# A change to a kernel

A Trainium2 kernel in raw Bass. Each change is traced through the code before it is run; then its result is given, and at the end why.

## The inputs

From the reference program:

~~~python
kernel_name = 'mk_decoder_postln_d2_seqx_r8_7eb2ee'
~~~

The reference program's inputs, by name, type and shape:

~~~text
x: float32 [8, 128, 256]
ctx_2048: float32 [8, 128, 256]
mask_Bx1xSxS_fk0: float32 [8, 1, 128, 128]
L0_attn_w_qkv: float32 [3072, 256]
L0_attn_w_out: float32 [256, 2048]
L0_attn_q_norm_w: float32 [64]
L0_attn_k_norm_w: float32 [64]
L0_xattn_Wq: float32 [256, 256]
L0_xattn_Wk: float32 [256, 256]
L0_xattn_Wv: float32 [256, 256]
L0_xattn_Wo: float32 [256, 256]
L0_xattn_gate: float32 [1, 32, 1, 1]
L0_ffn_gate_w: float32 [16, 256]
L0_ffn_w_gate: float32 [16, 176, 256]
L0_ffn_w_up: float32 [16, 176, 256]
L0_ffn_w_down: float32 [16, 256, 176]
L1_attn_W_qkv: float32 [768, 256]
L1_attn_b_qkv: float32 [768]
L1_attn_W_out: float32 [256, 256]
L1_attn_b_out: float32 [256]
L1_xattn_Wq: float32 [256, 256]
L1_xattn_bq: float32 [256]
L1_xattn_Wkv: float32 [256, 512]
L1_xattn_bkv: float32 [512]
L1_xattn_Wp: float32 [256, 256]
L1_xattn_bp: float32 [256]
L1_ffn_gate_w: float32 [256, 768]
L1_ffn_up_w: float32 [256, 768]
L1_ffn_down_w: float32 [768, 256]
L1_ffn_gate_scale: float32 [768]
L1_ffn_up_scale: float32 [768]
L1_ffn_down_scale: float32 [256]
~~~

## The kernel

This version passes the check below. Parts that the changes do not touch are left out, as marked.

~~~python
from contextlib import ExitStack
import numpy as np
import concourse.bass as bass
from concourse import mybir
F32 = mybir.dt.float32
BF16 = mybir.dt.bfloat16
FP8 = mybir.dt.float8e4
U32 = mybir.dt.uint32
I16 = mybir.dt.int16
FP16 = mybir.dt.float16
ALU = mybir.AluOpType
ACT = mybir.ActivationFunctionType
X = mybir.AxisListType.X
REDUCE_ABSMAX = bass.bass_isa.ReduceOp.absmax
P = 128
TILES = 8
D = 256
KD = D // P
# ... lines 19 to 27 left out
STK = 64
# ... lines 29 to 34 left out
HB0 = [sum(HB[:j]) for j in range(len(HB))]
RING = 16 * P
XB = 3
# ... lines 38 to 44 stand in the diff
    def __init__(self, keys):
        self.at = {key: n for n, key in enumerate(keys)}
        self.count = len(keys)
        assert len(self.at) == self.count
    def done(self, tile, key):
        return self.at[key] + 1
MIXED = [("x", 0), ("a", 0), ("x", 1), ("a", 1), ("x", 2), ("a", 2), ("x", 3), ("a", 3), ("x", 4), ("x", 5), ("x", 6),
         ("x", 7)]
LAST = TILES - 1
# ... lines 54 to 61 left out
AFTER = {0: [("x1",)], 1: [("qkx",)], 2: [("vx",)], 3: [("k",), ("qk",)],
         4: [("h", 0)], 5: [("q0",), ("d", 0)], 6: [("q1",), ("h", 1)], 7: [("kT",), ("d", 1)],
         8: [("q2",), ("h", 2), ("qT", 0)], 9: [("d", 2)], 10: [("q3",), ("h", 3), ("qT", 1)], 11: [("d", 3)],
# ... lines 65 to 69 left out
PROJ = ["k", "q0", "q1", "q2", "q3", "v"]
OWN, NEXT_BUT_ONE = ("h", "d"), ("k", "q0", "q1", "q2", "q3", "v", "kT", "qT", "r", "s")
def mixed(b):
    return b < LAST
def beside_expert(b, e, table):
    return [(what, *j) for what, *j in table.get(e, [])
# ... lines 76 to 81 left out
OPENING_PROJECTIONS = [("k", 0), ("q0", 0), ("v", 0), ("q1", 0), ("ck", 0), ("cv", 0), ("q2", 0), ("q3", 0), ("k", 1),
                       ("q0", 1), ("q1", 1), ("k2", 0), ("v2", 0), ("q2", 1), ("qkx", 0), ("q3", 1), ("vx", 0),
# ... lines 84 to 136 left out
GROUPS0 = [group for b in range(-1, TILES) for group in phase(b)]
G0 = Order(GROUPS0)
LANES, XINS = 2, 3
# ... lines 140 to 146 stand in the diff
X5_TURN, X5_FIRST, X5_REST, X5_SECOND, X5_LAST = 0, 1, 3, 4, 6
SCALE2, BIAS5 = 8, 2
HT = TILES // 2
# ... lines 150 to 156 stand in the diff
        keys += [("p", None if s is None else G1 * s + g) for g in (2, 3)] + [("qk1", p)]
# ... lines 158 to 164 stand in the diff
    keys += [("down", t) for t in range(HT)]
    return [(key, n) for key, n in keys if n is not None]
# ... lines 167 to 174 stand in the diff
    return 4 * (4 * (g // 4) + i) + g % 4
def head1(g, i):
    return 4 * i + g
# ... lines 178 to 180 left out
    at, end = e * F, (e + 1) * F
    edges = [at] + [n for n in range(RING, EF, RING) if at < n < end] + [end]
    return list(zip(edges[:-1], edges[1:]))
class Layer:
    def __init__(self, sem, name, transposes, projections):
        self.t, self.p = transposes, projections
        self.proj = sem(f"proj{name}")
# ... lines 188 to 193 left out
        self.shifted = sem(f"shifted{name}")
# ... lines 195 to 197 left out
class Norms:
    def __init__(self, sem, name, res, stats, mean_var, rstd):
# ... lines 200 to 202 left out
        self.x_ready = sem(f"x_ready{name}")
class Lane:
    def __init__(self, sem, i, xinT, qk_pad, qkT, v_wide, att, attT, x4T, q2, stack, max2, x6):
# ... lines 206 to 208 left out
        self.att, self.attT, self.x4T, self.q2, self.stack, self.max2 = att, attT, x4T, q2, stack, max2
        self.x6 = x6
        self.stored = sem(f"stored_lane{i}")
def decoder(nc, a, mid, keys_dram, values_dram, out, debug=6):
    ctx = ExitStack()
    with ctx:
# ... lines 215 to 232 left out
            def take(self, *dims, dt=F32):
                n = int(np.prod(dims)) // (1 if dt is F32 else 2)
                v = self.ap[:, self.at:self.at + n]
                self.at += n
                if dt is not F32:
                    v = v.bitcast(dt)
                if len(dims) == 1:
                    return v
                names = "abc"[:len(dims)]
                return v.rearrange(f"p ({' '.join(names)}) -> p {' '.join(names)}",
                                   **{c: d for c, d in zip(names[:-1], dims)})
        over = Region(w_qkv0[:].rearrange("p a b -> p (a b)"))
        w_qkv1 = over.take(KD, 3 * D)
        w_out1 = over.take(KD, D)
        w_q2 = over.take(KD, D)
        w_p2 = over.take(KD, D)
        b_qkv1 = over.take(3 * D)
        b_out1, b_q2, b_p2, s_down1 = (over.take(D) for _ in range(4))
# ... lines 251 to 267 left out
        x4s = over.take(TILES, D)
        stackTs = over.take(TILES, 8 * P, dt=BF16)
        q2ss = over.take(TILES, 4, H1)
        rest = over
        ident = sb("ident", [P, P])
        ident_b = sb("ident_b", [P, P], BF16)
# ... lines 274 to 287 left out
        kf, kq, r1, r2 = (over.take(D) for _ in range(4))
# ... lines 289 to 333 left out
        att = sb("att", [P, D])
        attT = sb("attT", [P, KD, P])
# ... lines 336 to 343 left out
        stack = big[:, 1536:1536 + H1 * STK // 2].bitcast(BF16).rearrange("p (h d) -> p h d", h=H1)
        ps_s = ps("ps_s", [P, 2, 512])
        ps_o = ps("ps_o", [P, 2, 512])
        ps_t = ps("ps_t", [P, 2, 512])
        ps_p = ps("ps_p", [P, 2, 512])
        def score_bank(at):
            if at < KV0:
                return ps_s[:, at % 2, :]
            return (ps_p if at // 2 % 2 else ps_s)[:, at % 2, :]
        ps_e = [ps_s[:, 0, :], ps_s[:, 1, :], ps_o[:, 1, :]]
        ps_d = ps_o[:, 0, :]
        def sliding_bank(t, g):
            return ps_o[:, 1 if t else g % 2, :]
        def out0_bank(t):
            return ps_o[:, 1, 0:D] if t else ps_s[:, 0, 0:D]
        def q_place(t, j):
            return (second_q if t == 1 else big)[:, 512 * j:512 * (j + 1)]
# ... lines 361 to 369 stand in the diff
            return hT[:, k % 6, :] if k < HB0[6] else probsT[:, 0, (k - HB0[6]) * P:(k - HB0[6] + 1) * P]
        def hT_batch(j):
            k = HB0[j] % 6
# ... lines 373 to 414 left out
        L0, L1 = Layer(sem, "0", T0, P0), Layer(sem, "1", T1, P1)
        N0 = Norms(sem, "0", res, stats, mean_var, rstd)
        taken1 = sem("taken1")
        q2_ready = sem("q2_ready")
# ... lines 419 to 421 left out
        exp2 = sem("exp2")
# ... lines 423 to 454 left out
        lanes = [
            Lane(sem, 0, xinT=xinT[:], qk_pad=pads(big[:, 0:2 * H1 * PAD]), qkT=bigT[:, 0:8, :],
                 v_wide=rest.take(nv1), att=att[:], attT=attT[:], x4T=xaT[:], q2=rest.take(D), stack=stack,
                 max2=rest.take(2, H1), x6=xc[:]),
            Lane(sem, 1, xinT=outs.take(KD, P), qk_pad=pads(v_all[:, 0:2 * H1 * PAD]),
                 qkT=bigT[:, 8:16, :], v_wide=rest.take(nv1), att=dups.take(D), attT=dups.take(KD, P),
                 x4T=outs.take(KD, P), q2=rest.take(D), stack=stack_of(keys.take(H1 * STK // 2)),
# ... lines 462 to 470 left out
        swapped += [free.take(8 * P, dt=BF16) for _ in range(5, TILES)]
        tts, gs = squares, probs[:, 0:2, :]
        N4, N5, N6 = (Norms(sem, f"_{n}", *zip(*((r, rest.take(6), rest.take(2), rest.take(1)) for r in pair)))
                      for n, pair in ((4, (res[:], dups.take(D))), (5, (xa[:], dups.take(D))),
                                      (6, (free.take(D), free.take(D)))))
        assert nv1 >= (H1 - 1) * (HD1 + 1) + WIDE
        for used in (rest, freed, outs, keys, dups, free, *homes):
            assert used.at <= used.ap.shape[-1]
        xins = [xin[:], flat(ctxT[:]), xin2]
        ld_mid = [sem(f"ld_mid{i}") for i in range(XINS)]
        def lane_of(t):
            return lanes[t % LANES]
# ... lines 483 to 500 left out
        def _(sp):
# ... lines 502 to 515 left out
            sp.wait_ge(L0.proj, P0.done(0, ("q3", 0)))
# ... lines 517 to 534 left out
            for b in range(-1, TILES):
# ... lines 536 to 542 left out
                if m < TILES:
                    sp.wait_ge(N0.x_ready, NORMS0.done(0, ("x1", n)))
                    sp.dma_start(xin[:], a["x"][m]).then_inc(ld_xin, 16)
                if n == LAST:
# ... lines 547 to 549 left out
                    for t, src in ((w_qkv1, two("wT_qkv1")), (b_qkv1, row("L1_attn_b_qkv", 3 * D)),
                                   (w_out1, two("wT_out1")), (w_q2, two("L1_xattn_Wq")), (w_p2, two("L1_xattn_Wp")),
                                   (b_out1, row("L1_attn_b_out", D)), (b_q2, row("L1_xattn_bq", D)),
# ... lines 553 to 565 left out
                if m + 1 < TILES:
                    sp.wait_ge(L0.proj, P0.done(0, ("v", m)))
# ... lines 568 to 575 left out
                if 0 <= b < LAST:
                    sp.wait_ge(N0.x_ready, NORMS0.done(0, ("x3", b)))
                    sp.dma_start(mid[b], xc[:]).then_inc(mid_stored, 16)
            def load_mid(t):
                sp.dma_start(xins[t % XINS], mid[t]).then_inc(ld_mid[t % XINS], 16)
# ... lines 581 to 586 left out
            sp.wait_ge(N0.x_ready, TILES * 3)
# ... lines 588 to 599 left out
            for t in range(XINS, TILES):
                sp.wait_ge(N4.x_ready, t - XINS + 1)
                load_mid(t)
            def swap_halves(t):
                sp.wait_ge(L1.trans_taken, L1.t.done(0, ("qs", t)))
                sp.dma_start(swapped[t][STK:P], stackTs[0:STK, t]).then_inc(ld_swapped[t], 16)
                sp.dma_start(swapped[t][0:STK], stackTs[STK:P, t]).then_inc(ld_swapped[t], 16)
            sp.wait_ge(L1.proj, L1.p.done(0, ("v1", LAST)))
            for t in range(3):
# ... lines 609 to 619 stand in the diff
                        sp.wait_ge(out2, t * (H1 - 1) + h + 1)
                    else:
                        sp.wait_ge(L1.proj, L1.p.done(0, ("av", t)))
                sp.dma_start(n2T[:, u % TURNS].rearrange("p (a b) -> p a b", a=TILES), n2[:, u % TURNS].bitcast(BF16),
                             transpose=True).then_inc(turned2[u % TURNS], 16)
            for lane in lanes:
                sp.sem_inc(lane.stored, 16)
            for t in range(TILES):
                sp.wait_ge(N6.x_ready, t + 1)
                sp.dma_start(out[t], lane_of(t).x6).then_inc(lane_of(t).stored, 16)
            for lane in lanes:
                sp.wait_ge(lane.stored, 16 * TILES // LANES + 16)
        @block.gpsimd
        def _(pool):
# ... lines 634 to 660 left out
                    nc.gpsimd.partition_all_reduce(v_recip, v_scale[:], P, REDUCE_ABSMAX).then_inc(c_amax, 1)
                power(("x3", b))
            def power1(N, t):
# ... lines 664 to 670 stand in the diff
                nc.gpsimd.tensor_tensor(att2(n), att2(n), v_scale[:], ALU.mult).then_inc(heads_2, 1)
            def bias5(n):
                pool.wait_ge(N4.x_ready, n + 1)
                pool.wait_ge(L1.trans_taken, L1.t.done(0, ("x4", n)))
                nc.gpsimd.tensor_tensor(x4s[:, n], x4s[:, n], b_p2, ALU.add).then_inc(biased5, 1)
            for u in range(TILES * H1):
                t, h = u // H1, u % H1
                q2s, max2 = q2ss[:, t], lane_of(t).max2
# ... lines 679 to 684 stand in the diff
                    scale2(t - 1)
                if 1 <= t <= LAST and h == AGGR5:
                    power1(N5, t - 1)
            scale2(LAST)
            power1(N5, LAST)
            for t in range(TILES):
                power1(N6, t)
        @block.scalar
        def _(act):
# ... lines 694 to 701 left out
            def evac(L, key, dst, n=512):
                act.wait_ge(L.trans, L.t.done(0, key))
                src = ps_t[:, L.t.at[key] % 2, 0:n]
                nc.scalar.activation(dst, src.bitcast(BF16) if dst.dtype == BF16 else src, ACT.Copy)\
                    .then_inc(L.trans_taken, 1)
            def sums_evac(b, n):
# ... lines 708 to 710 left out
                nc.scalar.activation(oT[:, n % 2, :], ps_o[:, 0, :], ACT.Copy).then_inc(oT_ready, 1)
# ... lines 712 to 719 left out
            def heads_phase(b):
                groups, sets = phase(b), set_steps(b)
                for s in range(len(groups) + 2):
# ... lines 723 to 734 left out
                    if s < len(groups):
                        at = G0.at[groups[s]]
                        act.wait_ge(L0.shifted, at + 1)
# ... lines 738 to 741 left out
            def square(t, c):
                key = (PROJ[c], t)
                act.wait_ge(L0.proj, P0.done(0, key))
                if t or c >= 2:
                    act.wait_ge(msq, t * 5 + c - 1)
                nc.scalar.activation(squares[:, (t * 5 + c) % 2, :], ps_p[:, P0.at[key] % 2, :], ACT.Square)\
# ... lines 748 to 763 left out
            def exp_pair(pair):
                for g in (2 * pair, 2 * pair + 1):
                    act.wait_ge(L0.shifted, g + 1)
# ... lines 767 to 774 left out
            def beside_experts(b):
# ... lines 776 to 779 left out
                evac(L0, ("ox", b), flat(attT[:]), D)
# ... lines 781 to 784 left out
                nc.scalar.activation(router[:, 1, 0:E], ps_p[:, P0.at["logits", b] % 2, 0:E], ACT.Exp,
# ... lines 786 to 853 left out
            def turned(key, n, dst, w=512):
                evac(L1, (key, n), dst if len(dst.shape) == 2 else flat(dst), w)
            def exps(s, pair):
                for G in (G1 * s + 2 * pair, G1 * s + 2 * pair + 1):
                    act.wait_ge(L1.shifted, G + 1)
                    nc.scalar.activation(probs[:, G % 4, :], probs[:, G % 4, :], ACT.Exp, scale=HD1 ** -0.5)\
                        .then_inc(L1.exped, 1)
            def probs_turned(s, pair):
                for G in (G1 * s + 2 * pair, G1 * s + 2 * pair + 1):
                    if G >= 2:
                        act.wait_ge(L1.summed, G - 1)
                    turned("p", G, probsT[:, G % 2, :])
            for i in range(STEPS_A):
                p, s, q, r = at_a(i)
                if p is not None:
                    turned("x3", p, lane_of(p).xinT, D)
                if q is not None:
                    turned("o1", q, lane_of(q).attT, D)
                if r is not None:
                    turned("qs", r, stackTs[:, r])
# ... lines 874 to 876 left out
                if q is not None:
                    turned("x4", q, lane_of(q).x4T, D)
                if s is not None:
                    exps(s, 1)
                if p is not None:
                    turned("qk0", p, lane_of(p).qkT[:, 0:4, :])
                if s is not None:
                    probs_turned(s, 1)
                if p is not None:
                    turned("qk1", p, lane_of(p).qkT[:, 4:8, :])
            def oq_take(n):
                act.wait_ge(oq_turned, n + 1)
                nc.scalar.activation(flat(lane_of(n).attT), tile_bank(n), ACT.Copy).then_inc(oq_taken, 1)
            def x5_first(n):
                act.wait_ge(x5_turned, n + 1)
                nc.scalar.activation(x5p[:, 0, :, n * P:(n + 1) * P], turned_tile(n), ACT.Copy).then_inc(first5, 1)
# ... lines 893 to 900 stand in the diff
                q2s = q2ss[:, t]
                nc.scalar.activation(n2[:, u % TURNS], flat(shared_scores(u)[:]),
                                     ACT.Exp, scale=q2s[:, 0, h:h + 1], bias=lane_of(t).max2[:, 1, h:h + 1],
                                     accum_out=q2s[:, 3, h:h + 1]).then_inc(exp2, 1)
# ... lines 905 to 930 left out
        def _(dve):
# ... lines 932 to 939 left out
            step(nc.vector.tensor_copy(ident_b[:], ident[:]))
# ... lines 941 to 957 left out
            def bank(L, key, w=512):
                return ps_p[:, L.p.at[key] % 2, 0:w]
            def norm_start(key, src, psum=None):
# ... lines 961 to 964 left out
                else:
                    ready, taken, at = L0.proj, L0.proj_taken, P0.done(0, key)
                dve.wait_ge(ready, at)
                nc.vector.tensor_tensor(res, bank(L0, key, D) if psum is None else psum, src[:], ALU.add)\
# ... lines 969 to 975 left out
            def norm_end(norm, dst):
                dve.wait_ge(N0.rstd_ready, NORMS0.done(0, norm))
                nc.vector.tensor_scalar(dst[:], N0.res[:], N0.mean_var[:, 0:1], N0.rstd[:], ALU.subtract, ALU.mult)\
                    .then_inc(N0.x_ready, 1)
# ... lines 980 to 986 left out
            def group_step(groups, s):
# ... lines 988 to 990 left out
                if now:
# ... lines 992 to 994 left out
                    if is_masked(now):
                        if at >= 4:
                            dve.wait_ge(L0.trans, T0.done(0, ("p", *GROUPS0[at - 4])))
                        nc.vector.tensor_tensor(p, scores_of(at), mask_in[:].unsqueeze(1).broadcast_to([P, GH, P]),
                                                ALU.add).then_inc(L0.masked, 1)
                if ahead:
# ... lines 1001 to 1005 left out
                    nc.vector.tensor_tensor(q, q if is_masked(ahead) else scores_of(last),
                                            row_max[:, last % 4, :].unsqueeze(2).broadcast_to([P, GH, P]),
                                            ALU.subtract).then_inc(L0.shifted, 1)
# ... lines 1009 to 1054 left out
            def take(key, dst, n):
                dve.wait_ge(L0.proj, P0.done(0, key))
                nc.vector.tensor_copy(dst, heads(bank(L0, key, n * dst.shape[-1]), n)).then_inc(L0.proj_taken, 1)
# ... lines 1058 to 1093 left out
            def rotate_x(n):
                hh = HDX // 2
                dve.wait_ge(L0.proj, P0.done(0, ("qkx", n)))
                if not n:
                    dve.wait_ge(normed, 5 + 4)
                src = bank(L0, ("qkx", n)).rearrange("p (s h d) -> p s h d", s=2, h=HX)
                t1 = ropes[:, 0, :].rearrange("p (s h d) -> p s h d", s=2, h=HX)
                t2 = ropes[:, 1, :].rearrange("p (s h d) -> p s h d", s=2, h=HX)
                for s in range(2):
                    nc.vector.tensor_tensor(t1[:, s], src[:, s], rope_x[:, 0, s, :].unsqueeze(1)
                                            .broadcast_to([P, HX, HDX]), ALU.mult)
                    nc.vector.tensor_tensor(t2[:, s, :, 0:hh], src[:, s, :, hh:HDX], rope_x[:, 1, s, 0:hh].unsqueeze(1)
                                            .broadcast_to([P, HX, hh]), ALU.mult)
                    ins = nc.vector.tensor_tensor(t2[:, s, :, hh:HDX], src[:, s, :, 0:hh], rope_x[:, 1, s, hh:HDX]
                                                  .unsqueeze(1).broadcast_to([P, HX, hh]), ALU.mult)
# ... lines 1109 to 1112 left out
            def context_bias(n, what):
                dve.wait_ge(ld_kv2, 16 * 2)
                if what == "kf":
                    dve.wait_ge(L0.proj, P0.done(0, ("k2", n)))
                    nc.vector.tensor_tensor(kf, bank(L0, ("k2", n), D), b_kv2[:, 0:D], ALU.add)\
                        .then_inc(L0.proj_taken, 1)
                else:
                    dve.wait_ge(L0.proj, P0.done(0, ("v2", n)))
                    dve.wait_ge(values_stored, n * 16 + 16)
                    nc.vector.tensor_tensor(value_tile, bank(L0, ("v2", n), D), b_kv2[:, D:2 * D], ALU.add)\
                        .then_inc(L0.proj_taken, 1)
            def route(b):
                dve.wait_ge(L0.proj, P0.done(0, ("logits", b)))
                lg = bank(L0, ("logits", b), E)
# ... lines 1127 to 1140 left out
            def per_head(i):
                return key_scale[:, i, :].unsqueeze(2).broadcast_to([P, H1, HD1])
# ... lines 1143 to 1171 left out
            def round_fp8(name, j):
                src, dst = {"gate": (ffn_gate, w_gate1), "up": (ffn_up, w_up1), "down": (ffn_down, w_down1)}[name]
                src = src[:, j * PIECE:(j + 1) * PIECE]
                dst = flat(dst)[:, j * PIECE:(j + 1) * PIECE]
                f8a, f8b = round_low.bitcast(FP8)[:, 0:PIECE], round_high.bitcast(FP8)[:, 0:PIECE]
                if j == 0:
                    dve.wait_ge(ld_w["down1" if name == "down" else "ffn"], 16 if name == "down" else 16 * 2)
                step(nc.vector.tensor_scalar(f8a, src, FP8_MAX, -FP8_MAX, ALU.min, ALU.max, saturate=False))
                step(nc.vector.tensor_scalar(f8b, src, 0.5, None, ALU.mult, saturate=False))
                step(nc.vector.tensor_scalar(round_sel.bitcast(U32), src.bitcast(U32), 1, 31,
                                             ALU.logical_shift_left, ALU.logical_shift_right))
                step(nc.vector.tensor_copy(dst, f8a))
                step(nc.vector.tensor_scalar(round_two, f8b, 2.0, None, ALU.mult))
                step(nc.vector.copy_predicated(dst, round_sel.bitcast(U32), round_two))
            def beside_experts(b):
                n, m = b + 1, b + 2
# ... lines 1188 to 1193 stand in the diff
                    take(("cv", n), avx[:, :, 0:HDX], HX)
                sums_taken(b, 3)
                dve.wait_ge(o_read, b * 4 + 4)
                nc.vector.tensor_tensor(att[:], att[:], res[:], ALU.add).then_inc(heads_x, 1)
# ... lines 1198 to 1208 left out
                for e in range(E):
# ... lines 1210 to 1233 left out
                    if b == LAST and e == E - 4:
                        for lane in lanes:
                            step(nc.vector.memset(lane.stack, 0.0))
# ... lines 1237 to 1245 left out
            def pair_shifted(pair):
# ... lines 1247 to 1250 left out
                for g in (2 * pair, 2 * pair + 1):
# ... lines 1252 to 1254 left out
                    nc.vector.tensor_tensor(heads(probs[:, g % 4, :], GH), heads(score_bank(g), GH),
                                            row_max[:, g % 4, :].unsqueeze(2).broadcast_to([P, GH, P]),
                                            ALU.subtract).then_inc(L0.shifted, 1)
# ... lines 1258 to 1322 left out
            def norm_in(N, t, key, add, scale=None, more=None):
                res, stats, mean_var = (x[t % LANES] for x in (N.res, N.stats, N.mean_var))
                op = ALU.add if scale is None else ALU.mult
                if t >= LANES:
                    dve.wait_ge(N.x_ready, t - LANES + 1)
                if key == "down" and t >= HT:
                    dve.wait_ge(last_down, t - HT + 1)
                    link1(nc.vector.tensor_tensor(res, last_sums(t), scale, op))
                else:
                    dve.wait_ge(L1.proj, L1.p.done(0, (key, t)))
                    nc.vector.tensor_tensor(res, bank(L1, (key, t), D), add if scale is None else scale, op)\
                        .then_inc(L1.proj_taken, 1)
                    dve.wait_ge(L1.proj_taken, L1.p.done(0, (key, t)))
                link1(nc.vector.tensor_tensor(res, res, add if more is None else more, ALU.add))
                link1(nc.vector.bn_stats(stats, res))
                carry_wait()
                link1(nc.vector.bn_aggr(mean_var, stats))
                nc.vector.tensor_scalar(mean_var[:, 1:2], mean_var[:, 1:2], LN_EPS, None, ALU.add)\
                    .then_inc(N.varied, 1)
            def norm_out(N, t, dst):
                dve.wait_ge(N.rstd_ready, t + 1)
                nc.vector.tensor_scalar(dst, N.res[t % LANES], N.mean_var[t % LANES][:, 0:1], N.rstd[t % LANES],
                                        ALU.subtract, ALU.mult).then_inc(N.x_ready, 1)
            def shift_pair(s, pair):
                for G in (G1 * s + 2 * pair, G1 * s + 2 * pair + 1):
                    psum, m = heads(ps_s[:, G % 2, :], GH), row_max[:, G % 4, :]
# ... lines 1349 to 1353 left out
                    nc.vector.tensor_tensor(heads(probs[:, G % 4, :], GH), psum,
                                            m.unsqueeze(2).broadcast_to([P, GH, P]), ALU.subtract)\
                        .then_inc(L1.shifted, 1)
            def take(q):
                lane = lane_of(q)
                o1 = ps_o[:, q % 2, 0:H1 * (HD1 + 1)].rearrange("p (a m d) -> p m a d", a=4, d=HD1 + 1)
                r1x = recips[:, q % 2, 0:H1].rearrange("p (m a) -> p m a", a=4)
                dve.wait_ge(L1.summed, G1 * q + G1)
                link1(nc.vector.reciprocal(r1x, o1[:, :, :, HD1]))
                nc.vector.tensor_tensor(lane.att.rearrange("p (m a d) -> p m a d", a=4, d=HD1), o1[:, :, :, 0:HD1],
                                        r1x.unsqueeze(3).broadcast_to([P, H1 // 4, 4, HD1]), ALU.mult)\
                    .then_inc(taken1, 1)
            def add_bias(p, i):
                lane, name = lane_of(p), ("q1", "k1", "v1")[i]
                dst = lane.v[:, :, 0:HD1] if i == 2 else lane.qk_pad[:, H1 * i:H1 * (i + 1), 0:HD1]
# ... lines 1369 to 1375 stand in the diff
                nc.vector.tensor_tensor(q2, bank(L1, ("q2", q), D), b_q2, ALU.add).then_inc(L1.proj_taken, 1)
# ... lines 1377 to 1392 stand in the diff
                    take(q)
                if s is not None:
                    shift_pair(s, 0)
                if p is not None:
                    add_bias(p, 0)
                if q is not None:
                    norm_in(N4, q, "out1", xins[q % XINS], more=b_out1)
                if p is not None:
                    add_bias(p, 1)
                if q is not None:
                    norm_out(N4, q, x4s[:, q])
                if s is not None:
                    shift_pair(s, 1)
                if p is not None:
                    if p < LANES:
                        link1(nc.vector.memset(lane_of(p).v_wide, 1.0))
                    add_bias(p, 2)
                if i == 1:
                    dve.wait_ge(ld_values, 16)
                    nc.vector.tensor_tensor(values, values, v_recip.unsqueeze(1).broadcast_to([P, TILES, D]), ALU.mult)\
                        .then_inc(v_quantised, 1)
                    dve.wait_ge(v_quantised, 1)
# ... lines 1415 to 1422 stand in the diff
                key, r = ("av", t), recips[:, t % 2, 0:H1]
                dve.wait_ge(L1.proj, L1.p.done(0, key))
                link1(nc.vector.reciprocal(r, q2ss[:, t, 3, :]))
                nc.vector.scalar_tensor_tensor(heads(att2(t), H1), heads(bank(L1, key, D), H1), float(1 << 24),
                                               r.unsqueeze(2).broadcast_to([P, H1, HD1]), ALU.mult, ALU.mult)\
# ... lines 1428 to 1437 left out
            def add5(n):
                if n >= LANES:
                    dve.wait_ge(N5.x_ready, n - LANES + 1)
                dve.wait_ge(biased5, n + 1)
                dve.wait_ge(out2_done, n + 1)
                return nc.vector.tensor_tensor(N5.res[n % LANES], tile_bank(n), x4s[:, n], ALU.add)
# ... lines 1444 to 1455 left out
            def out5(n):
                norm_out(N5, n, x4s[:, n])
            dve.wait_ge(ld_w["scales1"], 16)
            link1(nc.vector.tensor_scalar(scales1[:, 2, :], scales1[:, 0, :], 0.5, None, ALU.mult))
# ... lines 1460 to 1470 stand in the diff
                    step5 = mark(add5(t - 1))
                if 1 <= t <= LAST and h == STATS5:
# ... lines 1473 to 1491 left out
            def in6(d):
                norm_in(N6, d, "down", None, scale=s_down1, more=x4s[:, d])
            def out6(d):
                dve.wait_ge(lane_of(d).stored, 16 * (d // LANES) + 16)
                norm_out(N6, d, lane_of(d).x6)
# ... lines 1497 to 1521 left out
        def _(pe):
            pe.wait_ge(ld_ident, 16)
            def project(L, key, xTi, w, col, width, kk=None):
                n, last = L.p.at[key], w.shape[1]
                kk = range(last) if kk is None else kk
                if n >= 2 and kk[0] == 0:
                    pe.wait_ge(L.proj_taken, L.p.done(0, key) - 2)
                for k in kk:
                    ins = nc.tensor.matmul(ps_p[:, n % 2, 0:width], xTi[:, k, :], w[:, k, col:col + width],
                                           start=(k == 0), stop=(k == last - 1))
                if kk[-1] == last - 1:
                    ins.then_inc(L.proj, 1)
            def transpose(L, key, src, nblocks, bf=False, fill=0, ready=None):
# ... lines 1535 to 1537 left out
                dense(ps_t[:, t % 2, :], fill)
                if ready:
                    pe.wait_ge(*ready)
                dst = ps_t[:, t % 2, :].bitcast(BF16) if bf else ps_t[:, t % 2, :]
                for i in range(nblocks):
                    ins = nc.tensor.transpose(dst[:, i * P:(i + 1) * P], src(i), ident_b[:] if bf else ident[:])
# ... lines 1544 to 1546 left out
            def dense(bank, count):
                for _ in range(count):
                    nc.tensor.matmul(bank.rearrange("p (a b) -> p a b", a=4), ident_b[:],
                                     ident_b[:].unsqueeze(1).broadcast_to([P, 4, P]), start=True, stop=True)
            def pair_scores(first):
                kind, t, g = first
                at = G0.at[first]
                if at < KV0:
                    if at:
                        pe.wait_ge(L0.shifted, at)
                else:
# ... lines 1558 to 1560 left out
                    else:
                        pe.wait_ge(L0.shifted, at - 2)
                if kind == "a":
                    for j in range(2):
                        nc.tensor.matmul(heads(score_bank(at + j), GH), ident_b[:],
                                         mask_window[:].unsqueeze(1).broadcast_to([P, GH, P]), start=True, stop=False)
# ... lines 1567 to 1644 left out
            def out0(n, blocks):
                if blocks[0] == 0:
                    if n:
                        pe.wait_ge(out0_ready, n * KV0 + KV0)
                    else:
                        pe.wait_ge(L0.shifted, KV0)
# ... lines 1651 to 1658 left out
            def down_batch(b, j):
# ... lines 1660 to 1665 left out
                ins.then_inc(downed if k < FB - 1 else L0.proj, 1)
# ... lines 1667 to 1708 left out
            def beside_experts(b):
                n, m = b + 1, b + 2
                following = n < TILES
                pe.wait_ge(L0.shifted, G0.done(0, phase(b)[-1]))
# ... lines 1713 to 1776 left out
            def opening():
# ... lines 1778 to 1821 left out
                project(L0, ("k2", 0), ctxT, w_kv2, 0, D)
# ... lines 1823 to 1828 left out
                project(L0, ("v2", 0), ctxT, w_kv2, D, D)
                out0(0, range(12, 16))
                k0_transposes(1)
                project_in(1, "q2")
# ... lines 1833 to 1838 left out
                project(L0, ("vx", 0), xT[1], w_x, 2 * D, D)
# ... lines 1840 to 1850 left out
            def turn(key, n, src, nblocks, bf=False):
                transpose(L1, (key, n), src, nblocks, bf=bf)
            def turned(key, n):
                pe.wait_ge(L1.trans_taken, L1.t.done(0, (key, n)))
            def causal_scores(s, pair):
                lane, G = lane_of(s), G1 * s + 2 * pair
                if G:
                    pe.wait_ge(L1.shifted, G)
                for j in range(2):
                    nc.tensor.matmul(heads(ps_s[:, j, :], GH), ident_b[:],
                                     mask_causal[:].unsqueeze(1).broadcast_to([P, GH, P]), start=True, stop=False)
                for n in range(GH):
                    for j in range(2):
                        g = 2 * pair + j
                        rows, at = slice(PAD * g, PAD * g + HD1), head1(g, n) // 4
                        ins = nc.tensor.matmul(ps_s[:, j, n * P:(n + 1) * P], lane.qkT[rows, at, :],
                                               lane.qkT[rows, 4 + at, :], start=False, stop=n == GH - 1)
                        if n == GH - 1:
                            ins.then_inc(L1.scores, 1)
            def causal_turns(s, pair):
                for G in (G1 * s + 2 * pair, G1 * s + 2 * pair + 1):
                    pe.wait_ge(L1.exped, G + 1)
                    turn("p", G, lambda n: probs[:, G % 4, n * P:(n + 1) * P], GH)
            def causal_sums(s, pair):
                w = HD1 + 1
                for G in (G1 * s + 2 * pair, G1 * s + 2 * pair + 1):
                    group_sum(L1, 0, G, lambda n: wide(ps_o[:, s % 2, :], GH * (G % G1) + n, w),
                              lambda n: wide(lane_of(s).v_wide, head1(G % G1, n), w))
            for i in range(STEPS_A):
                p, s, q, r = at_a(i)
                if s is not None:
                    turned("qk1", s)
                    causal_scores(s, 0)
                if p is not None:
                    pe.wait_ge(ld_mid[p % XINS], 16 * (p // XINS) + 16)
                    turn("x3", p, lambda k: xins[p % XINS][:, k * P:(k + 1) * P], KD)
                if q is not None:
                    pe.wait_ge(taken1, q + 1)
                    turn("o1", q, lambda k: lane_of(q).att[:, k * P:(k + 1) * P], KD)
                if r is not None:
                    pe.wait_ge(q2_ready, r + 1)
                    turn("qs", r, lambda n: lane_of(r).stack[:, 2 * n:2 * n + 2, :].rearrange("p a b -> p (a b)"), 8,
                         bf=True)
                if p is not None:
                    turned("x3", p)
                    project(L1, ("q1", p), lane_of(p).xinT, w_qkv1, 0, D)
                if q is not None:
                    turned("o1", q)
                    project(L1, ("out1", q), lane_of(q).attT, w_out1, 0, D)
                if s is not None:
                    causal_turns(s, 0)
                if p is not None:
                    project(L1, ("k1", p), lane_of(p).xinT, w_qkv1, D, D)
                if s is not None:
# ... lines 1905 to 1907 left out
                    if s >= 2:
                        pe.wait_ge(taken1, s - 1)
                    pe.wait_ge(L1.proj_taken, L1.p.done(0, ("v1", s)))
# ... lines 1911 to 1918 stand in the diff
                if p is not None:
                    pe.wait_ge(L1.proj_taken, L1.p.done(0, ("q1", p)))
                    turn("qk0", p, lambda n: padded(lane_of(p).qk_pad, 4 * n), 4)
                if s is not None:
                    causal_turns(s, 1)
                if q is not None:
                    turned("x4", q)
                    project(L1, ("q2", q), lane_of(q).x4T, w_q2, 0, D)
                if p is not None:
                    pe.wait_ge(L1.proj_taken, L1.p.done(0, ("k1", p)))
# ... lines 1929 to 1945 stand in the diff
                    ins = nc.tensor.transpose(tile_bank(n)[:, k * P:(k + 1) * P], att2(n)[:, k * P:(k + 1) * P], ident[:])
                ins.then_inc(oq_turned, 1)
            def out_project(n):
                pe.wait_ge(oq_taken, n + 1)
                for k in range(KD):
                    ins = nc.tensor.matmul(tile_bank(n), lane_of(n).attT[:, k, :], w_p2[:, k, :], start=(k == 0),
                                           stop=(k == KD - 1))
                ins.then_inc(out2_done, 1)
            def x5_turn(n):
                pe.wait_ge(N5.x_ready, n + 1)
                for k in range(KD):
                    ins = nc.tensor.transpose(tile_bank(n)[:, k * P:(k + 1) * P], x4s[:, n, k * P:(k + 1) * P], ident[:])
                ins.then_inc(x5_turned, 1)
            def gate_and_up(b):
                half, j = b // IB, b % IB
                if j == 0:
                    pe.wait_ge(parts5, HT * (half + 1))
# ... lines 1963 to 1969 stand in the diff
                            ins = nc.tensor.matmul(block_banks(b)[:, i, :], w[:, k, j * P:(j + 1) * P],
                                                   x5p[:, part, k, half * HALF:(half + 1) * HALF],
                                                   start=(k + part == 0), stop=(k == KD - 1 and part == 2))
                ins.then_inc(gate_up1, 1)
            for u in range(HEADS + SUM_LAG):
                if u < HEADS:
                    t, h = u // H1, u % H1
                    if h == 0:
                        turned("qs", t)
# ... lines 1979 to 1996 stand in the diff
                    if h == 0:
# ... lines 1998 to 2004 stand in the diff
                                               n2T[:, v % TURNS, n * P:(n + 1) * P].bitcast(FP16),
                                               vals2[:, n, h * HD1:(h + 1) * HD1].bitcast(FP16), start=(n == 0),
                                               stop=(n == TILES - 1))
                    ins.then_inc(out2 if h < H1 - 1 else L1.proj, 1)
# ... lines 2009 to 2015 left out
                if u == HEADS:
# ... lines 2017 to 2024 left out
            def down(d):
                at = L1.p.at["down", d]
                pe.wait_ge(L1.proj_taken, at - 1)
                down_blocks(d, ps_p[:, at % 2, 0:D], range(IB)).then_inc(L1.proj, 1)
# ... lines 2029 to 2049 left out
def constants():
    pos = np.arange(P, dtype=np.float32)
    def tables(d):
# ... lines 2053 to 2056 left out
        return np.stack([np.cos(ang), np.sin(ang) * sign], 1).astype(np.float32)
# ... lines 2058 to 2064 left out
    c["rope_x"] = np.stack([x * np.float32(HDX ** -0.5), x], 2).astype(np.float32)
    return c
def lay_out(inputs):
# ... lines 2068 to 2081 left out
    both = np.concatenate([g["L0_ffn_w_gate"], g["L0_ffn_w_up"]], axis=1)
# ... lines 2083 to 2086 left out
    arrays["ffn_scales"] = np.ascontiguousarray(np.stack([g["L1_ffn_gate_scale"], g["L1_ffn_up_scale"]])
# ... lines 2088 to 2090 left out
def build(nc, arrays, debug=6):
# ... lines 2092 to 2095 left out
    keys = nc.dram_tensor("keys", (TILES, P, H1 // 2, P), BF16, kind="Internal").ap()
# ... lines 2097 to 2106 left out
~~~

## The check

Each version is built for the chip and then run in the instruction-level simulator with its race detector on. The run must end, and the outputs must be finite and agree with the reference within bounds. A version can fail by a data race, a semaphore race, a deadlock, NaN or inf, wrong values, a read of memory that it has not written, or a refusal by the build. The simulator fills memory that was never written with NaN and refuses most reads of bytes that still belong to an earlier tile.

## Change 1, to the kernel above

~~~diff
--- before.py
+++ after.py
@@ -38,7 +38,6 @@
 FBS = [2, 2, 1, 1]
 FB0 = [sum(FBS[:j]) for j in range(len(FBS))]
 WIDE = 128
-IDLE_FILL = 11
 GX = HX // GH
 G1 = H1 // GH
 class Order:
@@ -140,7 +139,8 @@
 TURNS = 6
 SUM_LAG = 5
 TURN_LAG = 7
-STEPS_A = TILES + 3
+STEPS_A = TILES + 1
+HEAD_START = 10
 def at_a(i):
     return [n if 0 <= n < TILES else None for n in (i, i - 1, i - 2, i - 3)]
 OQ_TURN, OQ_TAKE, OUT2, ADD5, STATS5, AGGR5, OUT5 = 10, 10, 11, 12, 13, 14, 15
@@ -150,7 +150,7 @@
 HALF = HT * P
 def transposes1():
     keys = []
-    for i in range(STEPS_A):
+    for i in range(STEPS_A + 2):
         p, s, q, r = at_a(i)
         keys += [("x3", p), ("o1", q), ("qs", r)]
         keys += [("p", None if s is None else G1 * s + g) for g in (0, 1)] + [("x4", q), ("qk0", p)]
@@ -158,7 +158,7 @@
     return [(key, n) for key, n in keys if n is not None]
 def projections1():
     keys = []
-    for i in range(STEPS_A):
+    for i in range(STEPS_A + 2):
         p, s, q, r = at_a(i)
         keys += [("q1", p), ("out1", q), ("k1", p), ("v1", p), ("q2", q)]
     keys += [("av", t) for t in range(TILES)]
@@ -167,8 +167,7 @@
 T1, P1 = Order(transposes1()), Order(projections1())
 PIECE = 512
 PIECES = [(name, j) for name in ("gate", "up", "down") for j in range(KD * I1 // PIECE)]
-ROUND_FROM = 2
-assert ROUND_FROM + len(PIECES) <= STEPS_A
+ROUND_AT = {i: PIECES[i:i + 1] for i in range(1, len(PIECES))}
 def head0(g, i):
     return 8 * (g // 2) + g % 2 + 2 * i
 def headx(g, i):
@@ -361,9 +360,9 @@
         def turned_heads(t):
             return (q0T, k0T) if t else (first_q0T, first_k0T)
         def shared_scores(u):
-            return (ps_s, ps_o, ps_t)[u % 3]
+            return (ps_s, ps_o)[u % 2] if u < HEAD_START else (ps_t, ps_s, ps_o)[(u - HEAD_START) % 3]
         def block_banks(b):
-            return ps_s if b % 2 == 0 else ps_o
+            return (ps_s, ps_o)[b % 2]
         def last_sums(d):
             return (ps_t if d < HT + 2 else block_banks(2 * IB - 2))[:, d % 2, 0:D]
         def hT_block(k):
@@ -609,11 +608,12 @@
                 swap_halves(t)
             sp.wait_ge(L1.scores, TILES * G1)
             swap_halves(5)
-            sp.wait_ge(L1.proj, L1.p.done(0, ("q2", LAST)))
-            for t in (3, 4, 6, 7):
-                swap_halves(t)
             for u in range(TILES * H1):
                 sp.wait_ge(exp2, u + 1)
+                if u == HEAD_START:
+                    sp.wait_ge(L1.proj, L1.p.done(0, ("q2", LAST)))
+                    for n in (3, 4, 6, 7):
+                        swap_halves(n)
                 if u >= TURNS:
                     t, h = (u - TURNS) // H1, (u - TURNS) % H1
                     if h < H1 - 1:
@@ -664,7 +664,7 @@
                 pool.wait_ge(N.varied, t + 1)
                 nc.gpsimd.tensor_tensor(N.rstd[t % LANES], N.mean_var[t % LANES][:, 1:2], neg_half[:, 0:1], ALU.pow)\
                     .then_inc(N.rstd_ready, 1)
-            for t in range(TILES):
+            for t in range(LAST):
                 power1(N4, t)
             def scale2(n):
                 pool.wait_ge(L1.proj_taken, L1.p.done(0, ("av", n)))
@@ -679,6 +679,8 @@
                 pool.wait_ge(maxed2, u + 1)
                 nc.gpsimd.tensor_scalar(max2[:, 1, h:h + 1], max2[:, 0, h:h + 1], q2s[:, 2, h:h + 1], LN255, ALU.mult,
                                         ALU.add).then_inc(max2_ready, 1)
+                if u == 1:
+                    power1(N4, LAST)
                 if h == BIAS5:
                     bias5(t)
                 if t >= 1 and h == SCALE2:
@@ -893,8 +895,14 @@
             def x5_second(n):
                 act.wait_ge(rest5, n + 1)
                 nc.scalar.activation(x5p[:, 1, :, n * P:(n + 1) * P], tmp_tile(n), ACT.Copy).then_inc(second5, 1)
+            turned("o1", LAST, lane_of(LAST).attT, D)
+            turned("qs", LAST - 1, stackTs[:, LAST - 1])
             for u in range(TILES * H1):
                 t, h = u // H1, u % H1
+                if u == 3:
+                    turned("x4", LAST, lane_of(LAST).x4T, D)
+                if u == 8:
+                    turned("qs", LAST, stackTs[:, LAST])
                 act.wait_ge(max2_ready, u + 1)
                 if u >= TURNS:
                     act.wait_ge(turned2[u % TURNS], 16 * (u // TURNS))
@@ -1188,6 +1196,8 @@
                 following = n < TILES
                 if not b:
                     dve.wait_ge(act_prep, 1)
+                if b == LAST:
+                    round_fp8(*PIECES[0])
                 sums_taken(b, 2)
                 if following:
                     take(("ck", n), heads(ak_flat, HX), HX)
@@ -1369,7 +1379,7 @@
                 dve.wait_ge(L1.proj, L1.p.done(0, (name, p)))
                 nc.vector.tensor_tensor(dst, heads(bank(L1, (name, p), D), H1),
                                         heads(b_qkv1[:, D * i:D * (i + 1)], H1), ALU.add).then_inc(L1.proj_taken, 1)
-            def queries(q):
+            def queries_scaled(q):
                 lane, q2s = lane_of(q), q2ss[:, q]
                 q2 = lane.q2
                 dve.wait_ge(L1.proj, L1.p.done(0, ("q2", q)))
@@ -1377,16 +1387,25 @@
                 dve.wait_ge(L1.proj_taken, L1.p.done(0, ("q2", q)))
                 link1(nc.vector.tensor_scalar(q2, q2, HD1 ** -0.5, None, ALU.mult))
                 link1(nc.vector.tensor_reduce(q2s[:, 0, :], heads(q2, H1), X, ALU.max, apply_absolute_value=True))
+            def queries_rounded(q):
+                q2s, q2 = q2ss[:, q], lane_of(q).q2
                 link1(nc.vector.tensor_scalar(q2s[:, 0, :], q2s[:, 0, :], 1.0 / 127.0, 1e-8, ALU.mult, ALU.max))
                 link1(nc.vector.reciprocal(q2s[:, 1, :], q2s[:, 0, :]))
                 link1(nc.vector.tensor_tensor(heads(q2, H1), heads(q2, H1), q2s[:, 1, :].unsqueeze(2)
                                               .broadcast_to([P, H1, HD1]), ALU.mult))
                 link1(nc.vector.tensor_scalar(q2, q2, ROUND, ROUND, ALU.add, ALU.subtract))
+            def queries_stacked(q):
+                lane, q2s = lane_of(q), q2ss[:, q]
+                q2 = lane.q2
                 link1(nc.vector.tensor_scalar(q2, q2, 127.0, -127.0, ALU.min, ALU.max))
                 nc.vector.tensor_scalar(q2s[:, 2, :], q2s[:, 0, :], -1.0, None, ALU.mult)
                 for part in range(3):
                     ins = nc.vector.tensor_copy(lane.stack[:, :, 16 * part:16 * part + 16], heads(q2, H1))
                 ins.then_inc(q2_ready, 1)
+            def queries(q):
+                queries_scaled(q)
+                queries_rounded(q)
+                queries_stacked(q)
             for i in range(STEPS_A):
                 p, s, q, r = at_a(i)
                 if q is not None:
@@ -1415,8 +1434,8 @@
                     nc.vector.tensor_scalar(values, values, ROUND, ROUND, ALU.add, ALU.subtract).then_inc(v_quantised, 1)
                     dve.wait_ge(v_quantised, 2)
                     nc.vector.tensor_scalar(vals2[:].bitcast(FP16), values, 127.0, -127.0, ALU.min, ALU.max).then_inc(v_quantised, 1)
-                if ROUND_FROM <= i < ROUND_FROM + len(PIECES):
-                    round_fp8(*PIECES[i - ROUND_FROM])
+                for piece in ROUND_AT.get(i, ()):
+                    round_fp8(*piece)
                 if q is not None:
                     queries(q)
             def take_shared(t):
@@ -1460,11 +1479,22 @@
             nc.vector.tensor_tensor(scales1[:, 3, :], scales1[:, 2, :], scales1[:, 1, :], ALU.mult)\
                 .then_inc(scaled_scales, 1)
             dve.wait_ge(scaled_scales, 1)
+            take(LAST)
             for u in range(TILES * H1):
                 t, h = u // H1, u % H1
                 max2 = lane_of(t).max2
                 dve.wait_ge(s2, u + 1)
                 nc.vector.tensor_reduce(max2[:, 0, h:h + 1], flat(shared_scores(u)[:]), X, ALU.max).then_inc(maxed2, 1)
+                if u == 1:
+                    norm_in(N4, LAST, "out1", xins[LAST % XINS], more=b_out1)
+                if u == 2:
+                    norm_out(N4, LAST, x4s[:, LAST])
+                if u == 4:
+                    queries_scaled(LAST)
+                if u == 5:
+                    queries_rounded(LAST)
+                if u == 6:
+                    queries_stacked(LAST)
                 if t >= 1 and h == TURN_LAG:
                     take_shared(t - 1)
                 if 1 <= t <= LAST and h == ADD5:
@@ -1911,8 +1941,6 @@
                     causal_sums(s, 0)
                 if p is not None:
                     project(L1, ("v1", p), lane_of(p).xinT, w_qkv1, 2 * D, D)
-                if q == LAST:
-                    dense(ps_s[:, 1, :], IDLE_FILL)
                 if q is not None:
                     pe.wait_ge(N4.x_ready, q + 1)
                     turn("x4", q, lambda k: x4s[:, q, k * P:(k + 1) * P], KD)
@@ -1929,17 +1957,12 @@
                     turn("qk1", p, lambda n: padded(lane_of(p).qk_pad, 16 + 4 * n), 4)
                 if s is not None:
                     causal_sums(s, 1)
-                if LAST in (s, q):
-                    dense(ps_s[:, 1, :], IDLE_FILL if s == LAST else 18)
             pe.wait_ge(ld_keys, 16 * 4)
             pe.wait_ge(v_quantised, 3)
-            pe.wait_ge(L1.shifted, TILES * G1)
-            pe.wait_ge(taken1, TILES)
             HEADS = TILES * H1
-            def keep_busy(bank):
-                for _ in range(4):
-                    nc.tensor.matmul(ps_p[:, bank, D:2 * D].rearrange("p (a b) -> p a b", a=2), ident_b[:],
-                                     ident_b[:].unsqueeze(1).broadcast_to([P, 2, P]), start=True, stop=True)
+            def queries_turned(n):
+                pe.wait_ge(q2_ready, n + 1)
+                turn("qs", n, lambda j: lane_of(n).stack[:, 2 * j:2 * j + 2, :].rearrange("p a b -> p (a b)"), 8, bf=True)
             def out_turn(n):
                 pe.wait_ge(heads_2, n + 1)
                 for k in range(KD):
@@ -1963,7 +1986,7 @@
                 if b >= 2:
                     pe.wait_ge(fused, b - 1)
                 else:
-                    pe.wait_ge(exp2, HEADS - 1 + b)
+                    pe.wait_ge(exp2, HEADS - 2 + b)
                 for i, w in ((0, w_gate1), (1, w_up1)):
                     for k in range(KD):
                         for part in range(3):
@@ -1979,18 +2002,37 @@
                         pe.wait_ge(ld_swapped[t], 16 * 2)
                     psum = shared_scores(u)
                     own, other = (w.rearrange("p (a b) -> p a b", a=8) for w in (stackTs[:, t], swapped[t]))
-                    if u == 2:
+                    if u == 0:
+                        pe.wait_ge(L1.shifted, TILES * G1)
+                    if u == 1:
+                        pe.wait_ge(taken1, TILES)
+                    if u == HEAD_START:
                         turned("qs", LAST)
-                    if u >= 3:
+                    if 2 <= u < HEAD_START:
+                        pe.wait_ge(exp2, u - 1)
+                    if u > HEAD_START:
                         pe.wait_ge(exp2, u - 2)
                     for n in range(2):
                         r = slice(STK * n, STK * n + STK)
                         ins = nc.tensor.matmul(psum[:, n, :], (own if h % 2 == n else other)[r, h // 2, :],
                                                keys2T[r, h % 2, :, h // 2, :], start=True, stop=True)
                     ins.then_inc(s2, 1)
-                if u < SUM_LAG:
-                    keep_busy(L1.p.at["av", 0] % 2)
-                else:
+                    if u == 0:
+                        pe.wait_ge(taken1, TILES)
+                        turn("o1", LAST, lambda k: lane_of(LAST).att[:, k * P:(k + 1) * P], KD)
+                        queries_turned(LAST - 1)
+                    if u == 1:
+                        turned("o1", LAST)
+                        project(L1, ("out1", LAST), lane_of(LAST).attT, w_out1, 0, D)
+                    if u == 3:
+                        pe.wait_ge(N4.x_ready, TILES)
+                        turn("x4", LAST, lambda k: x4s[:, LAST, k * P:(k + 1) * P], KD)
+                    if u == 4:
+                        turned("x4", LAST)
+                        project(L1, ("q2", LAST), lane_of(LAST).x4T, w_q2, 0, D)
+                    if u == 8:
+                        queries_turned(LAST)
+                if u >= SUM_LAG:
                     v = u - SUM_LAG
                     t, h = v // H1, v % H1
                     av = L1.p.at["av", t]
@@ -1998,7 +2040,9 @@
                         pe.wait_ge(L1.proj_taken, av - 1)
                         if t >= 2:
                             pe.wait_ge(rest5, t - 1)
-                    keep_busy(av % 2)
+                    for n in range(4):
+                        nc.tensor.matmul(ps_p[:, av % 2, D:2 * D].rearrange("p (a b) -> p a b", a=2), ident_b[:],
+                                         ident_b[:].unsqueeze(1).broadcast_to([P, 2, P]), start=True, stop=True)
                     pe.wait_ge(turned2[v % TURNS], 16 * (v // TURNS) + 16)
                     for n in range(TILES):
                         ins = nc.tensor.matmul(ps_p[:, av % 2, h * HD1:(h + 1) * HD1],
~~~

### Trace

1. Hunks in order.
- `IDLE_FILL` removed. `STEPS_A` 11 to 9, `HEAD_START = 10` added.
- `transposes1`/`projections1` keep 11 steps through `STEPS_A + 2`. `ROUND_AT` replaces `ROUND_FROM`.
- `shared_scores` rotates over two PSUM pairs until u=10, then over three; `block_banks` is rewritten.
- SP: swaps of 3, 4, 6, 7 move into the turn loop at u=10.
- Pool: `power1(N4, LAST)` moves to u=1.
- ACT: evacuations of o1 7 and qs 6 stand before the loop, x4 7 at u=3, qs 7 at u=8.
- DVE: piece 0 moves into `beside_experts(LAST)`, `queries` is split in three, and tile 7's tail runs at u=1, 2, 4, 5, 6.
- PE: fills and two waits removed, tail turns and projections put among the scores, `gate_and_up` wait lowered by one, `keep_busy` inlined.

2. Do the Orders still match the issue order? Steps 0 to 8 end with s=7, q=6, r=5. The key lists add i=9 (q=7, r=6) and i=10 (r=7): o1 7, qs 6, x4 7, qs 7 and out1 7, q2 7. PE issues o1 7 and qs 6 at u=0, out1 7 at u=1, x4 7 at u=3, q2 7 at u=4, qs 7 at u=8. ACT evacuates o1 7, qs 6, x4 7, qs 7. DVE takes out1 7 at u=1 and q2 7 at u=4, before any `av`. The index-based counts and `ps_t`/`ps_p` parities therefore agree.

3. Which wait guards each score bank? u=0 is `ps_s` after `L1.shifted >= TILES * G1`; u=1 is `ps_o` after `taken1 >= TILES`, which DVE supplies by `take(LAST)` before its loop. u=2 needs `exp2 >= 1`, which is exp 0 on `ps_s`; u=9 needs 8, which is exp 7 on `ps_o`. u=10 is `ps_t`, after `turned("qs", LAST)`; ACT's trans_taken count also covers x4 7 in the other bank. u=11 is `ps_s`, last used at u=8, and waits for 9. u=12 is `ps_o`, last used at u=9, and waits for 10. u=13 is `ps_t`, last used at u=10, and waits for 11. Each exp waits `max2_ready`, which follows DVE's maximum, so both readers have finished. No bank pair is left open.

4. Does the lowered `HEADS - 2 + b` release a bank too soon? With 128 heads, u=125 gives 115 % 3 = 1, `ps_s`; u=126 gives 2, `ps_o`; u=127 gives 0, `ps_t`. Block 0 writes `ps_s` and waits for 126, so exp 125 is done. Block 1 writes `ps_o` and waits for 127, so exp 126 is done. The later use of `ps_t` in `last_sums` needs exp 127: its second half waits `parts5 >= 8`, which needs tile 7's sums, which need `turned2` of head 127, started by SP after `exp2 >= 128`. That closes it transitively.

5. Can the interleaved tail deadlock?
- PE u=0 issues o1 7, then waits `q2_ready >= 7`, supplied by DVE's `queries(6)` at i=8. ACT evacuates both turns before exp 0.
- PE u=1 issues its score, then out1 7 after `turned("o1", LAST)`. DVE u=1 reduces, then `norm_in` raises `varied`. Pool u=1 writes max2, then the power. DVE u=2 reduces and `norm_out` gives x_ready 8.
- PE u=2 needs only exp 0. PE u=3 needs exp 1, issues its score, then x4 7. ACT evacuates x4 7 before exp 3.
- PE u=4 needs exp 2, which precedes that evacuation; then it projects q2 7. PE u=5 needs exp 3. Nothing here depends on a later score.
- DVE u=4 to 6 yields `q2_ready` 8. PE u=8 turns it, and ACT u=8 evacuates it before exp 8. PE u=9 needs exp 7; PE u=10 waits for that evacuation.
No cycle appears.

6. Does SP stall the turns? Sum v=0 at PE u=5 needs `turned2`, which SP starts after exp 0, no longer behind `q2` LAST. At u=10 SP waits `exp2 >= 11`; by then q2 7 is projected and all qs are evacuated. The first moved swap serves t=3, u=48. Placing these before that turn only delays one transpose. SP's out2 waits at u concern sum u-6, issued by PE at step u-1. This is consistent.

7. PSUM in `ps_p`: av 0 has the parity of out1 7, two keys earlier. Its h=0 wait `proj_taken >= av - 1` precedes the inlined filler, and DVE takes out1 7 at u=1. q2 7 stays in the other bank, so the filler does not collide with DVE's read. The Trainium skill's PSUM page says a start clears a whole bank's bits in the written quadrants; each head's group is opened and closed within its own turn, after its filler, so the clear breaks no sum. The old lead-in filler at u<5 is gone.

8. Lane 1 buffers of tile 7. `take(LAST)` overwrites `att` of tile 5 after `L1.summed`, behind PE's turn of it. `stack` is overwritten after proj out1 7, which PE issues after qs 5 at i=8. The PSUM reads of q2 7 follow `L1.proj`. The three query parts reload `q2` and `q2s` under the same names, and their chaining stays by `link1`. `norm_in` at t=7 waits `x_ready >= 6`, met.

9. The rounding pieces. The old assertion bounds len(PIECES) by 9. Keys 1 to 8 fit steps 0 to 8, and piece 0 runs in the last expert phase, so none is lost. Does piece 0 hang or overwrite live bytes? It waits `ld_w["ffn"] >= 32`; the load, and the places of `w_gate1` and `round_low`, stand in left-out lines. A load held behind `N0.x_ready >= TILES * 3` would hang, since DVE itself makes that count; the printed lines do not show such an order. The question stays undecided.

10. Do exp writes to `n2` or the DMA writes to `n2T` meet tail buffers (`w_out1`, `w_q2`, xins[1], lane 1), now alive into the score loop? Their allocation is left out. The swaps that reuse memory after `q2` LAST keep that wait, so the known reuse is still ordered.

11. Removed names: `keep_busy` and `IDLE_FILL` have no remaining printed use; their uses in the printed hunks were removed or inlined.

12. Weighing: bank rotation, tail order, counts and reuse waits all close on printed lines. The riskiest accesses are piece 0's early writes and the early `n2` writes, whose places are unseen. The riskiest visible new access, score u=10 on `ps_t`, is closed by `turned("qs", LAST)`. The forecast is a pass, with a race in the unseen layout as the main alternative.

Verdict before the run: it passes the check (chance of passing: 68 in 100).

### Result

The version passed the check.

## Why change 1 passed

A near version failed with a data race:

~~~text
PsumBankConflict: PSUM bank conflict (core 0): DVE READ(ps_p) and the earlier PE WRITE(ps_p) both use PSUM bank 6, partitions 0-31, and nothing orders them: the earlier instruction is PE instruction #4729 and engine DVE is only synchronized with PE instructions through #4719.
Prior Instruction I-15897 :  PE Matmult out=[dt.float32@ps_p_set+256:[[1024, 128], [1, 256]]] in=[dt.bfloat16@ident_b_set:[[128, 128], [0, 2], [1, 128]], dt.bfloat16@ident_b_set:[[128, 128], [1, 128]]] start_tensor_calc=True stop_tensor_calc=True tile_size=(128, 128) tile_position=(0, 0) 
[cut]
~~~

From that version to this one:

~~~diff
--- before.py
+++ after.py
@@ -1961,8 +1961,4 @@
             pe.wait_ge(v_quantised, 3)
             HEADS = TILES * H1
-            def keep_busy(bank):
-                for _ in range(4):
-                    nc.tensor.matmul(ps_p[:, bank, D:2 * D].rearrange("p (a b) -> p a b", a=2), ident_b[:],
-                                     ident_b[:].unsqueeze(1).broadcast_to([P, 2, P]), start=True, stop=True)
             def queries_turned(n):
                 pe.wait_ge(q2_ready, n + 1)
@@ -2037,7 +2033,5 @@
                     if u == 8:
                         queries_turned(LAST)
-                if u < SUM_LAG:
-                    keep_busy(L1.p.at["av", 0] % 2)
-                else:
+                if u >= SUM_LAG:
                     v = u - SUM_LAG
                     t, h = v // H1, v % H1
@@ -2047,5 +2041,7 @@
                         if t >= 2:
                             pe.wait_ge(rest5, t - 1)
-                    keep_busy(av % 2)
+                    for n in range(4):
+                        nc.tensor.matmul(ps_p[:, av % 2, D:2 * D].rearrange("p (a b) -> p a b", a=2), ident_b[:],
+                                         ident_b[:].unsqueeze(1).broadcast_to([P, 2, P]), start=True, stop=True)
                     pe.wait_ge(turned2[v % TURNS], 16 * (v // TURNS) + 16)
                     for n in range(TILES):
~~~

The place most easily broken is `ps_p` around tile 7's tail. By `projections1`, ("out1", 7) has index 38, ("q2", 7) 39 and ("av", 0) 40. So out1 and av 0 share half 0, which is likely the message's bank 6.

PE projects out1 7 at u=1, and DVE reads it in `norm_in(N4, LAST, "out1", ...)`. In the near version `keep_busy(L1.p.at["av", 0] % 2)` ran at every u below 5; at u=1 and u=2, after out1 7 and before the `N4.x_ready` wait of u=3, nothing made it wait for that read. The message's write, `ps_p_set+256`, is that filler; the DVE read is likely out1 7. Columns 256 to 511 against 0 to 255 do not help: the Trainium skill's PSUM page and the message both count by bank and partitions.

This version drops that branch. The filler now runs only under `if u >= SUM_LAG:`. At v=0 it follows `pe.wait_ge(L1.proj_taken, av - 1)`, that is 39, which covers index 38. At later tiles the same wait covers the key two before.

In the kernel before the change, out1 7 was projected ahead of the score loop. There PE's `pe.wait_ge(N4.x_ready, q + 1)` before x4 7 put DVE's read ahead of every `keep_busy`. Moving the tail among the scores removed that order.

On a chip. No chip run of this version is shown, and a pass in the simulator leaves that open.

The trace in hindsight. The forecast was right. Step 7 decided this place: it gave av 0 the parity of out1 7, put the `proj_taken` wait before the filler and noted that the lead-in filler at u<5 is gone. The recount agrees: 38, 40 and a wait for 39. Step 12 named piece 0's writes and the early `n2` writes as the riskiest accesses, and score u=10 on `ps_t` as the riskiest visible new one; the near run points to the filler. Steps 9 and 10 rested on left-out lines; the pass settles their doubts about piece 0 and the early `n2` writes for the simulator only.

To carry over. When work on a PSUM bank is moved in among filler matmuls, check that each filler waits for the other engine's read of that bank, even where the columns are disjoint.
